# A change to a kernel

A Trainium2 kernel in Tile for eight cores. Each change is traced through the code before it is run; then its result is given, and at the end why.

## The inputs

From the reference program:

~~~python
kernel_name = 'mk_xattn_ffn_d1_seqx_r4_1a51a3'
~~~

The reference program's inputs, by name, type and shape, before any split over the cores:

~~~text
x: bfloat16 [4, 512, 512]
ctx_2048: bfloat16 [4, 512, 512]
L0_xattn_Wh: bfloat16 [4, 128, 128]
L0_xattn_wg_w: bfloat16 [512, 512]
L0_xattn_wo_w: bfloat16 [512, 512]
L0_xattn_gn_gamma: bfloat16 [512]
L0_xattn_gn_beta: bfloat16 [512]
L0_ffn_Wg: bfloat16 [16, 512]
L0_ffn_W1: bfloat16 [16, 352, 512]
L0_ffn_W3: bfloat16 [16, 352, 512]
L0_ffn_W2: bfloat16 [16, 512, 352]
L0_ffn_Ws1: bfloat16 [704, 512]
L0_ffn_Ws3: bfloat16 [704, 512]
L0_ffn_Ws2: bfloat16 [512, 704]
~~~

## The kernel

This version passes the check below.

~~~python
import numpy as np
import ml_dtypes
from contextlib import ExitStack
import concourse.bass as bass
from concourse import mybir
from concourse.masks import make_identity
BF = mybir.dt.bfloat16
F32 = mybir.dt.float32
I32 = mybir.dt.int32
ALU = mybir.AluOpType
ACT = mybir.ActivationFunctionType
AX = mybir.AxisListType
ORDERED = {mybir.EngineType.PE, mybir.EngineType.DVE, mybir.EngineType.Activation}
GROUPS = [list(range(8))]
H, HD, S, D, NB = 4, 128, 512, 512, 4
CAP = 64
LN_EPS = 1e-5
GN_EPS = 1e-3
CH = (0, 128, 224)
SCH = (0, 128, 256, 384, 512, 576)
def input_shard_spec():
    e = ("core_a", "core_b", "hbm")
    return {
        "x": (None, e, None),
    }
def decay_table():
    gam = 1.0 - 2.0 ** (-5.0 - np.arange(H, dtype=np.float64))
    idx = np.arange(S, dtype=np.float64)
    expo = idx[None, :] - idx[:, None]
    dm = np.where(expo[None] <= 0, gam[:, None, None] ** np.minimum(expo, 0)[None], 0.0)
    dm = dm / np.sqrt(dm.sum(-1))[:, None, :] / np.sqrt(HD)
    t = dm.reshape(H, 8, 32, 2, 4, 128).transpose(1, 5, 0, 4, 3, 2)
    t = np.ascontiguousarray(t).reshape(8, 128, H * 4 * 64)
    odd = np.broadcast_to((np.arange(8) % 2)[:, None, None], (8, 128, 2)) ^ np.array([0, 1])
    return np.concatenate([t, odd], axis=2).astype(ml_dtypes.bfloat16)
def kernel(tc, ins, outs):
    with ExitStack() as es:
        es.enter_context(tc.manual_schedule(engines=ORDERED))
        body(tc, ins, outs[0], es)
def body(tc, ins, out, es):
    nc = tc.nc
    V, A, G, T, SP = nc.vector, nc.scalar, nc.gpsimd, nc.tensor, nc.sync
    mtab = nc.inline_tensor(decay_table(), name="decay_table")
    cp = es.enter_context(tc.sbuf_pool(name="const", bufs=1))
    bg = es.enter_context(tc.sbuf_pool(name="big", bufs=2))
    wk = es.enter_context(tc.sbuf_pool(name="work", bufs=2))
    pp = es.enter_context(tc.psum_pool(name="psum", bufs=7))
    att = ExitStack()
    ap = att.enter_context(tc.sbuf_pool(name="attn", bufs=1))
    pw = es.enter_context(tc.psum_pool(name="psumw", bufs=1))
    def ps(shape, dt=F32):
        return pp.tile(shape, dt, name="ps", tag="ps")
    A.preload_act_table_set("natural_log_exp_and_others")
    epst = cp.tile([128, 2], F32, name="epst")
    V.memset(epst[:, 0:1], LN_EPS)
    V.memset(epst[:, 1:2], GN_EPS)
    wz = cp.tile([128, 512], BF, name="wz")
    V.memset(wz[:], 0.0)
    wps = pw.tile([128, 512], F32, name="wps")
    def warm(n, cols=512):
        for _ in range(n):
            T.matmul(wps[:, 0:cols], lhsT=wz[:, 0:128], rhs=wz[:, 0:cols], start=True, stop=True)
    x_sb = ap.tile([128, 2, D], BF, name="x_sb")
    SP.dma_start(out=x_sb[:], in_=ins["x"][:].rearrange("b (s a) d -> (b s) a d", a=2))
    whT = ap.tile([128, H * HD], BF, name="whT")
    SP.dma_start_transpose(out=whT[:], in_=ins["L0_xattn_Wh"][:].rearrange("h d e -> (h d) e"))
    pid = SP.partition_id()
    gb = ap.tile([8, 128], BF, name="gb")
    SP.dma_start(out=gb[0:4, :], in_=ins["L0_xattn_gn_gamma"][:].rearrange("(k p) -> k p", p=128))
    SP.dma_start(out=gb[4:8, :], in_=ins["L0_xattn_gn_beta"][:].rearrange("(k p) -> k p", p=128))
    ctx = bg.tile([128, NB, 4, D], BF, name="ctx", tag="big")
    for b in range(NB):
        SP.dma_start(out=ctx[:, b], in_=ins["ctx_2048"][b].rearrange("(j p) d -> p j d", p=128))
    wg = ap.tile([128, 4, D], BF, name="wg")
    SP.dma_start(out=wg[:], in_=ins["L0_xattn_wg_w"][:].rearrange("(k p) n -> p k n", p=128))
    mtp = ap.tile([128, H * 4 * 64 + 2], BF, name="mtp")
    SP.dma_start(out=mtp[:], in_=mtab[bass.ds(pid, 1)].rearrange("a p f -> (a p) f"))
    mt = mtp[:, 0:H * 256].rearrange("p (h j s) -> p h j s", h=H, j=4)
    wo = ap.tile([128, 4, D], BF, name="wo")
    SP.dma_start(out=wo[:], in_=ins["L0_xattn_wo_w"][:].rearrange("(k p) n -> p k n", p=128))
    wgT = cp.tile([128, 4, 16], BF, name="wgT")
    SP.dma_start_transpose(out=wgT[:], in_=ins["L0_ffn_Wg"][:])
    ws1T = cp.tile([128, 4, 704], BF, name="ws1T")
    ws3T = cp.tile([128, 4, 704], BF, name="ws3T")
    ws2T = cp.tile([128, 6, D], BF, name="ws2T")
    SP.dma_start_transpose(out=ws1T[:], in_=ins["L0_ffn_Ws1"][:])
    SP.dma_start_transpose(out=ws3T[:], in_=ins["L0_ffn_Ws3"][:])
    SP.dma_start_transpose(out=ws2T[:, 0:5], in_=ins["L0_ffn_Ws2"][:, 0:640])
    SP.dma_start_transpose(out=ws2T[:, 5], in_=ins["L0_ffn_Ws2"][:, 576:704])
    w1T = cp.tile([128, 4, 704], BF, name="w1T")
    w3T = cp.tile([128, 4, 704], BF, name="w3T")
    w2T = cp.tile([128, 3, 2 * D], BF, name="w2T")
    for w, n in ((w1T, "L0_ffn_W1"), (w3T, "L0_ffn_W3")):
        SP.dma_start_transpose(out=w[:], in_=ins[n][bass.ds(pid * 2, 2)].rearrange("e i d -> (e i) d"))
    w2f = ins["L0_ffn_W2"][bass.ds(pid * 2, 2)].rearrange("e d i -> (e d) i")
    SP.dma_start_transpose(out=w2T[:, 0:2], in_=w2f[:, 0:256])
    SP.dma_start_transpose(out=w2T[:, 2], in_=w2f[:, 224:352])
    ident = cp.tile([128, 128], BF, name="ident")
    make_identity(nc, ident[:])
    less = ap.tile([128, 128], BF, name="less")
    G.memset(less[:], -1.0 / D)
    tri = cp.tile([128, 128], BF, name="tri")
    G.memset(tri[:], 1.0)
    G.affine_select(out=tri[:], in_=tri[:], compare_op=ALU.is_gt, fill=0.0, base=0,
                    pattern=[[1, 128]], channel_multiplier=-1)
    G.affine_select(out=tri[:], in_=tri[:], compare_op=ALU.not_equal, fill=-128.0, base=0,
                    pattern=[[1, 128]], channel_multiplier=-1)
    avg = cp.tile([128, 128], BF, name="avg")
    G.memset(avg[:], 1.0 / D)
    slot = cp.tile([128, CAP, 16], BF, name="slot")
    G.iota(slot[:], pattern=[[1, CAP], [0, 16]], base=-128, channel_multiplier=0, allow_small_or_imprecise_dtypes=True)
    gm8 = cp.tile([128, 2, 8], F32, name="gm8")
    V.memset(gm8[:], -1.0)
    def rstd_of(dst, var, eps):
        A.activation(dst, var, ACT.Ln, bias=epst[:, eps:eps + 1])
        A.activation(dst, dst, ACT.Exp, scale=-0.5)
    def moments(src):
        st = wk.tile([128, 6], F32, name="st")
        V.bn_stats(st[:], src)
        mv = wk.tile([128, 2], F32, name="mv")
        V.bn_aggr(mv[:], st[:])
        return mv
    def rstd(mv):
        rs = wk.tile([128, 1], F32, name="rs")
        rstd_of(rs[:], mv[:, 1:2], 0)
        return rs
    warm(9)
    xn = ap.tile([128, 2, D], BF, name="xn")
    mvs = [moments(x_sb[:, a]) for a in range(2)]
    rss = [rstd(mv) for mv in mvs]
    for a in range(2):
        V.tensor_scalar(xn[:, a], x_sb[:, a], mvs[a][:, 0:1], rss[a][:], ALU.subtract, ALU.mult)
    whd = lambda h: whT[:, h * 128:(h + 1) * 128]
    gm = ap.tile([128, H, 128], BF, name="gm")
    wbar = ap.tile([128, H, 128], BF, name="wbar")
    wc = ap.tile([128, H, 128], BF, name="wc")
    p = ps([128, H, 128])
    for h in range(H):
        T.matmul(p[:, h], lhsT=whd(h), rhs=whd(h), start=True, stop=True)
    A.copy(gm[:], p[:])
    xnT = ap.tile([128, 4, 256], BF, name="xnT")
    pt = ps([128, 4, 2, 128], BF)
    for a in range(2):
        for k in range(4):
            T.transpose(pt[:, k, a], xn[:, a, k * 128:(k + 1) * 128], ident[:])
    V.tensor_copy(xnT[:], pt[:].rearrange("p k a t -> p k (a t)"))
    p = ps([128, H, 128])
    p2 = ps([128, H, 128])
    for h in range(H):
        T.matmul(p[:, h], lhsT=whd(h), rhs=less[:], start=True, stop=True)
        T.matmul(p2[:, h], lhsT=whd(h), rhs=ident[:], start=True, stop=False)
        T.matmul(p2[:, h], lhsT=whd(h), rhs=less[:], start=False, stop=True)
    A.copy(wbar[:], p[:])
    A.copy(wc[:], p2[:])
    ctxT = bg.tile([128, NB, H, S], BF, name="ctxT", tag="big")
    def flip_ctx(b):
        for hh in range(2):
            p = ps([128, 2, 4, 128], BF)
            for h in range(2):
                for j in range(4):
                    c0 = (2 * hh + h) * 128
                    T.transpose(p[:, h, j], ctx[:, b, j, c0:c0 + 128], ident[:])
            dst = ctxT[:, b, 2 * hh:2 * hh + 2].rearrange("p h t -> p (h t)")
            src = p[:].rearrange("p h j t -> p (h j t)")
            if hh == 0:
                V.tensor_copy(dst, src)
            else:
                A.copy(dst, src)
    qT = ap.tile([128, H, 256], BF, name="qT")
    wT = ap.tile([128, 4, 256], BF, name="wT")
    wG = ap.tile([128, 4, 256], BF, name="wG")
    wB = ap.tile([128, 4, 256], BF, name="wB")
    gbT = cp.tile([128, 8], F32, name="gbT")
    def queries(hh):
        p = ps([128, 2, 256])
        for h in range(2):
            T.matmul(p[:, h], lhsT=gm[:, 2 * hh + h], rhs=xnT[:, 2 * hh + h], start=True, stop=True)
        A.copy(qT[:, 2 * hh:2 * hh + 2], p[:])
    def gate(kk):
        p = ps([128, 2, 256])
        for k2 in range(2):
            for k in range(4):
                c0 = (2 * kk + k2) * 128
                T.matmul(p[:, k2], lhsT=wg[:, k, c0:c0 + 128], rhs=xnT[:, k], start=k == 0, stop=k == 3)
        A.activation(wT[:, 2 * kk:2 * kk + 2], p[:], ACT.Relu)
    def gate_scale(k):
        V.tensor_scalar(wG[:, k], wT[:, k], gbT[:, k:k + 1], None, ALU.mult)
        V.tensor_scalar(wB[:, k], wT[:, k], gbT[:, 4 + k:5 + k], None, ALU.mult)
    at = ap.tile([128, H, 4, 64], BF, name="at")
    uT = ap.tile([128, H, 256], BF, name="uT")
    def scores(h):
        p = ps([128, 4, 64])
        for j in range(4):
            for b in range(NB):
                T.matmul(p[:, j], lhsT=ctxT[:, b, h, j * 128:(j + 1) * 128],
                         rhs=qT[:, h].rearrange("p (a t) -> p a t", a=2)[:, :, b * 32:(b + 1) * 32],
                         start=b == 0, stop=b == 3)
        tm = wk.tile([128, 4, 64], BF, name="tm")
        A.activation(tm[:], p[:], ACT.Abs)
        tb = wk.tile([128, 4, 64], BF, name="tb")
        V.tensor_tensor(tb[:], tm[:], mt[:, h], ALU.mult)
        V.tensor_scalar(at[:, h], tb[:], 1.0, None, ALU.max)
    def mix(h):
        p = ps([128, 2, 128])
        for b in range(NB):
            for j in range(4):
                T.matmul(p[:, :, b * 32:(b + 1) * 32], lhsT=ctx[:, b, j, h * 128:(h + 1) * 128], rhs=at[:, h, j],
                         start=j == 0, stop=j == 3)
        A.copy(uT[:, h], p[:].rearrange("p a t -> p (a t)"))
    def project(h, a):
        for g in range(H):
            T.matmul(po[a][:, g], lhsT=wc[:, h] if g == h else wbar[:, h], rhs=uT[:, h, a * 128:(a + 1) * 128],
                     start=h == 0 and g == 0, stop=h == 3 and g == 3, skip_group_check=True)
    def shift(a, ks):
        for k in ks:
            T.matmul(px[a][:], lhsT=wB[:, k, a * 128:(a + 1) * 128], rhs=wo[:, k], start=False, stop=False)
    pgb = ps([128, 8], BF)
    T.transpose(pgb[:], gb[:], ident[0:8, 0:8])
    V.tensor_copy(gbT[:], pgb[:])
    px = [ps([128, D]) for _ in range(2)]
    for a in range(2):
        T.matmul(px[a][:], lhsT=ident[:], rhs=x_sb[:, a], start=True, stop=False)
    flip_ctx(0)
    queries(0)
    queries(1)
    for b in range(1, NB):
        flip_ctx(b)
    for h in range(H):
        scores(h)
    gate(0)
    mix(0)
    mix(1)
    gate(1)
    po = [ps([128, H, 128]) for _ in range(2)]
    for a in range(2):
        project(0, a)
    mix(2)
    for k in range(4):
        gate_scale(k)
    for a in range(2):
        project(1, a)
    mix(3)
    for a in range(2):
        project(2, a)
    shift(0, range(4))
    project(3, 0)
    project(3, 1)
    t1 = ap.tile([128, 2, 4, 128], BF, name="t1")
    zT = ap.tile([128, 2, 4, 128], BF, name="zT")
    rv = ap.tile([128, 2, 128], F32, name="rv")
    rb = ap.tile([128, 2, 128], BF, name="rb")
    half = lambda t, a: t[:, :, a * 128:(a + 1) * 128]
    sq = []
    for a in range(2):
        s = wk.tile([128, H, 128], BF, name="sq")
        A.activation(s[:], po[a][:], ACT.Square)
        V.tensor_tensor(t1[:, a], po[a][:], half(wG, a), ALU.mult)
        sq.append(s)
    def variance(a):
        pv = ps([128, 128])
        for g in range(H):
            T.matmul(pv[:], lhsT=avg[:], rhs=sq[a][:, g], start=g == 0, stop=g == 3)
        A.activation(rv[:, a], pv[:], ACT.Ln, bias=epst[:, 1:2])
        A.activation(rb[:, a], rv[:, a], ACT.Exp, scale=-0.5)
        V.tensor_tensor(zT[:, a], t1[:, a], rb[:, a].unsqueeze(1).broadcast_to([128, 4, 128]), ALU.mult)
    def residual(a):
        for k in range(4):
            T.matmul(px[a][:], lhsT=zT[:, a, k], rhs=wo[:, k], start=False, stop=k == 3)
    shift(1, (0, 1))
    variance(0)
    shift(1, (2, 3))
    variance(1)
    residual(0)
    residual(1)
    oddf = cp.tile([128, 2], F32, name="oddf")
    G.tensor_copy(oddf[:], mtp[:, H * 256:H * 256 + 2])
    wgP = cp.tile([128, 4, 8, 2], BF, name="wgP")
    wgt = cp.tile([128, 4, 8, 2], BF, name="wgt")
    wg4 = wgT[:].rearrange("p k (s e) -> p k s e", e=2)
    G.tensor_scalar(wgt[:], wg4, oddf[:, 1:2], None, ALU.mult)
    for e in range(2):
        G.tensor_scalar(wgP[:, :, :, e], wg4[:, :, :, 1 - e], oddf[:, 0:1], None, ALU.mult)
    G.tensor_tensor(wgP[:], wgP[:], wgt[:], ALU.add)
    G.memset(ws2T[0:64, 5], 0.0)
    G.memset(w2T[0:32, 2], 0.0)
    att.close()
    fb = es.enter_context(tc.sbuf_pool(name="spill", bufs=1))
    xn2 = cp.tile([128, 2, D], BF, name="xn2")
    x1 = cp.tile([128, 2, D], F32, name="x1")
    xn2T = cp.tile([128, 4, 256], BF, name="xn2T")
    cw = cp.tile([128, 2, 16], BF, name="cw")
    f = cp.tile([128, 2, 16], BF, name="f")
    rk = cp.tile([128, 2, 16], BF, name="rk")
    rt = lambda n, w: wk.tile([128, w], F32, name=n)
    ex, mk, mx = ([rt(n + str(a), w) for a in range(2)] for n, w in (("ex", 16), ("mk", 16), ("mx", 1)))
    def flip_tokens(a, copy):
        p = ps([128, 4, 128], BF)
        for k in range(4):
            T.transpose(p[:, k], xn2[:, a, k * 128:(k + 1) * 128], ident[:])
        copy(half(xn2T, a), p[:])
    def logits(a):
        pl = ps([128, 16])
        for k in range(4):
            T.matmul(pl[:], lhsT=xn2T[:, k, a * 128:(a + 1) * 128], rhs=wgP[:, k].rearrange("p s e -> p (s e)"),
                     start=k == 0, stop=k == 3)
        return pl
    def top(a, pl):
        V.tensor_reduce(mx[a][:], pl[:], AX.X, ALU.max, negate=True)
        A.activation(ex[a][:], pl[:], ACT.Exp, bias=mx[a][:])
    def route(a):
        exg = ex[a][:].rearrange("p (g e) -> p g e", g=4)
        V.tensor_reduce(gm8[:, a, 0:4], exg, AX.X, ALU.max)
        g8 = rt("g8", 8)
        V.max(g8[:], gm8[:, a])
        V.scalar_tensor_tensor(mk[a][:].rearrange("p (g e) -> p g e", g=4),
                               gm8[:, a, 0:4].unsqueeze(2).broadcast_to([128, 4, 4]), g8[:, 1:2],
                               exg, ALU.is_ge, ALU.mult)
        m8 = rt("m8", 8)
        V.max(m8[:], mk[a][:])
        V.tensor_scalar(f[:, a], mk[a][:], m8[:, 3:4], None, ALU.is_ge)
    def weights(a):
        sm = rt("sm", 1)
        V.tensor_reduce(sm[:], ex[a][:], AX.X, ALU.add)
        rc = rt("rc", 1)
        V.reciprocal(rc[:], sm[:])
        V.scalar_tensor_tensor(cw[:, a], mk[a][:], rc[:], f[:, a], ALU.mult, ALU.mult)
    hs = cp.tile([128, 6, 256], BF, name="hs")
    acc = cp.tile([128, 2, D], F32, name="acc")
    def shared_up(a, i):
        p = ps([128, 2, 2, 128])
        for w, wt in enumerate((ws1T, ws3T)):
            for c in range(2):
                c0 = SCH[2 * i + c]
                for k in range(4):
                    T.matmul(p[:, w, c], lhsT=wt[:, k, c0:c0 + 128], rhs=half(xn2T, a)[:, k],
                             start=k == 0, stop=k == 3)
        return a, i, p
    def shared_act(a, i, p):
        sl = wk.tile([128, 2, 128], BF, name="sl")
        A.activation(sl[:], p[:, 0], ACT.Silu)
        V.tensor_tensor(half(hs, a)[:, 2 * i:2 * i + 2], sl[:], p[:, 1], ALU.mult)
    def shared_down(a):
        p = ps([128, D])
        for c in range(6):
            T.matmul(p[:], lhsT=hs[:, c, a * 128:(a + 1) * 128], rhs=ws2T[:, c], start=c == 0, stop=c == 5)
        V.tensor_tensor(acc[:, a], p[:], x1[:, a], ALU.add)
    over = cp.tile([128, 1], I32, name="over")
    def count_over():
        p = ps([128, 2, 16])
        T.matmul(p[:], lhsT=avg[:], rhs=f[:], start=True, stop=True)
        top = wk.tile([128, 1], F32, name="top")
        V.tensor_reduce(top[:], p[:], AX.XY, ALU.max)
        V.tensor_scalar(over[:], top[:], (CAP + 0.5) / D, None, ALU.is_gt)
    def serve_over():
        n = nc.values_load(over[0:1, 0:1], min_val=0, max_val=1)
        with tc.If(n > 0, preferred_fallthrough_block=False):
            wres = cp.tile([128, 2, 8, 2], F32, name="wres")
            V.scalar_tensor_tensor(wres[:].rearrange("p a s e -> p a (s e)"), rk[:], float(CAP - 128), cw[:],
                                   ALU.is_ge, ALU.mult)
            wex = cp.tile([128, 2, 8, 2], F32, name="wex")
            V.tensor_scalar(wex[:], wres[:], oddf[:, 1:2], None, ALU.mult)
            for e in range(2):
                V.scalar_tensor_tensor(wex[:, :, :, e], wres[:, :, :, 1 - e], oddf[:, 0:1], wex[:, :, :, e],
                                       ALU.mult, ALU.add)
            wcol = wex[:].rearrange("p a s e -> p a (s e)")
            with tc.For_i(0, 16, 1) as i:
                wT13 = []
                for n_, nm in (("L0_ffn_W1", "n1"), ("L0_ffn_W3", "n3")):
                    nat = fb.tile([128, 3, D], BF, name="nat", tag="nat")
                    for c in range(3):
                        SP.dma_start(out=nat[:, c], in_=ins[n_][bass.ds(i, 1), CH[c]:CH[c] + 128]
                                     .rearrange("e i d -> (e i) d"))
                    wt = fb.tile([128, 4, 384], BF, name="wt" + nm)
                    for c in range(3):
                        p = ps([128, 4, 128], BF)
                        for k in range(4):
                            T.transpose(p[:, k], nat[:, c, k * 128:(k + 1) * 128], ident[:])
                        V.tensor_copy(wt[:, :, c * 128:(c + 1) * 128], p[:])
                    wT13.append(wt)
                nat2 = fb.tile([128, 4, 352], BF, name="nat2")
                SP.dma_start(out=nat2[:], in_=ins["L0_ffn_W2"][bass.ds(i, 1)]
                             .rearrange("e (k p) i -> p (e k) i", p=128))
                wt2 = fb.tile([128, 3, D], BF, name="wt2")
                for c in range(3):
                    p = ps([128, 4, 128], BF)
                    for k in range(4):
                        T.transpose(p[:, k], nat2[:, k, CH[c]:CH[c] + 128], ident[:])
                    V.tensor_copy(wt2[:, c], p[:].rearrange("p k d -> p (k d)"))
                G.memset(wt2[0:32, 2], 0.0)
                ho = fb.tile([128, 3, 256], BF, name="ho")
                for c in range(3):
                    p = ps([128, 2, 256])
                    for w in range(2):
                        for k in range(4):
                            T.matmul(p[:, w], lhsT=wT13[w][:, k, c * 128:(c + 1) * 128], rhs=xn2T[:, k],
                                     start=k == 0, stop=k == 3)
                    so = fb.tile([128, 256], BF, name="so")
                    A.activation(so[:], p[:, 0], ACT.Silu)
                    V.tensor_tensor(ho[:, c], so[:], p[:, 1], ALU.mult)
                for a in range(2):
                    p = ps([128, D])
                    for c in range(3):
                        T.matmul(p[:], lhsT=ho[:, c, a * 128:(a + 1) * 128], rhs=wt2[:, c],
                                 start=c == 0, stop=c == 2)
                    V.scalar_tensor_tensor(x1[:, a], p[:], wcol[:, a, bass.ds(i, 1)], x1[:, a],
                                           ALU.mult, ALU.add)
    sel = [cp.tile([128, CAP, 16], BF, name=f"sel{i}") for i in range(2)]
    xs = [cp.tile([128, 8, 4, 128], BF, name=f"xs{i}") for i in range(2)]
    xr = [cp.tile([128, 8, 4, 128], BF, name=f"xr{i}") for i in range(2)]
    def rank(a):
        pr = ps([128, 16])
        T.matmul(pr[:], lhsT=tri[:], rhs=f[:, a], start=True, stop=True)
        V.tensor_copy(rk[:, a], pr[:])
    def select(a):
        V.tensor_tensor(sel[a][:], slot[:], rk[:, a].unsqueeze(1).broadcast_to([128, CAP, 16]), ALU.is_equal)
    def by_slot(t):
        return t[:].rearrange("p c (s e) -> p s e c", e=2)
    def pack(a, k):
        for g in range(2):
            p = ps([128, 4, 128])
            T.matmul(p[:].rearrange("p s (e c) -> p s e c", e=2), lhsT=xn2[:, a, k * 128:(k + 1) * 128],
                     rhs=by_slot(sel[a])[:, 4 * g:4 * g + 4], start=True, stop=True)
            if g == 0 or k == 3:
                A.copy(xs[a][:, 4 * g:4 * g + 4, k], p[:])
            else:
                V.tensor_copy(xs[a][:, 4:8, k], p[:])
    def dispatch(a):
        with tc.collective(replica_groups=GROUPS, shared_outs=[xr[a][:]], sems=1, stream=f"xr{a}") as cc:
            (recv,) = cc.sems
            inc = cc.remote_dma_broadcast_einops(
                xr[a][:].rearrange("p r k c -> p r (k c)"), xs[a][:].rearrange("p s k c -> p s (k c)"),
                remote_sem=recv, rearrange="R p S f -> S p R f")
            cc.wait_inc(recv, inc, acquire=[xr[a][:]])
    ret = [cp.tile([128, 8, 128], BF, name=f"ret{i}") for i in range(2)]
    def weigh(a):
        sw = wk.tile([128, CAP, 16], BF, name="sw")
        V.tensor_tensor(sw[:], sel[a][:], cw[:, a].unsqueeze(1).broadcast_to([128, CAP, 16]), ALU.mult)
        sw2 = wk.tile([128, 8, 2, CAP], BF, name="sw2")
        G.tensor_copy(sw2[:], by_slot(sw))
        return sw2
    def weigh_flip(a, sw2):
        p = ps([128, 8, 128], BF)
        for r in range(8):
            T.transpose(p[:, r], sw2[:, r].rearrange("p e c -> p (e c)"), ident[:])
        V.tensor_copy(ret[a][:], p[:])
    def picked(a, e, k):
        base = xr[a][:, 0, k]
        lead = tuple(base.ap[0])
        if e == 0:
            return bass.AP(base.tensor, base.offset, [lead, (1024, 4), (512 + CAP, 2), (1, CAP)])
        return bass.AP(base.tensor, base.offset + 512, [lead, (1024, 4), (CAP - 512, 2), (1, CAP)])
    def up(a, e):
        hT = wk.tile([128, 3, 512], BF, name="hT", bufs=3)
        for c in range(3):
            pa = []
            for w in (w1T, w3T):
                p = ps([128, 512])
                for k in range(4):
                    c0 = e * 352 + CH[c]
                    T.matmul(p[:].rearrange("p (j q c) -> p j q c", q=2, c=CAP), lhsT=w[:, k, c0:c0 + 128],
                             rhs=picked(a, e, k), start=k == 0, stop=k == 3)
                pa.append(p)
            sl = wk.tile([128, 512], BF, name="sle")
            A.activation(sl[:], pa[0][:], ACT.Silu)
            V.tensor_tensor(hT[:, c], sl[:], pa[1][:], ALU.mult)
        return hT
    ys = [cp.tile([128, 1, 8, D], BF, name="ys0"), cp.tile([128, 2, 8, D // 2], BF, name="ys1")]
    def down(a, e, hT, cb=0):
        n = ys[a].shape[3]
        for j in range(4):
            p = ps([128, n])
            for c in range(3):
                T.matmul(p[:], lhsT=hT[:, c, j * 128:(j + 1) * 128],
                         rhs=w2T[:, c, e * D + cb * n:e * D + (cb + 1) * n], start=c == 0, stop=c == 2)
            A.copy(ys[a][0:64, cb, 2 * j + e], p[0:64])
            V.tensor_copy(ys[a][64:128, cb, 2 * j + 1 - e], p[64:128])
    rcv = bg.tile([128, 2, 8 * D], BF, name="rcv", tag="big")
    fa = bg.tile([128, 2, 8 * D], BF, name="fa", tag="big")
    fin = [cp.tile([128, D], BF, name=f"fin{i}") for i in range(2)]
    def block(t, a, cb):
        n = ys[a].shape[3]
        return t[:, a, cb * 8 * n:(cb + 1) * 8 * n].rearrange("p (r f) -> p r f", r=8)
    def to_owner(a, cb=0):
        dst = block(rcv, a, cb)
        with tc.collective(replica_groups=GROUPS, shared_outs=[dst], sems=1, stream=f"rcv{a}{cb}") as cc:
            (recv,) = cc.sems
            inc = cc.remote_dma_broadcast_einops(dst, ys[a][:, cb], remote_sem=recv, rearrange="R p S f -> S p R f")
            cc.wait_inc(recv, inc, acquire=[dst])
    def finish(a, cb=0):
        n = ys[a].shape[3]
        src, dst, cols = block(rcv, a, cb), block(fa, a, cb), slice(cb * n, (cb + 1) * n)
        p = ps([128, n])
        for r in range(8):
            T.matmul(p[:], lhsT=ret[a][:, r], rhs=src[:, r], start=r == 0, stop=r == 7)
        V.tensor_tensor(fin[a][:, cols], p[:], acc[:, a, cols], ALU.add)
        with tc.collective(replica_groups=GROUPS, shared_outs=[dst], sems=1, stream=f"fa{a}{cb}") as cc:
            (recv,) = cc.sems
            inc = cc.remote_dma_broadcast_einops(dst, fin[a][:, cols], remote_sem=recv, repeat="R p f -> S p R f")
            cc.wait_inc(recv, inc, acquire=[dst])
    def store(a, cb=0):
        n = ys[a].shape[3]
        src = block(fa, a, cb)
        return [(SP if b % 2 == 0 else A).dma_start(
            out=out[b].rearrange("(r s a) d -> a s r d", a=2, s=32)[a][:, :, cb * n:(cb + 1) * n],
            in_=src[b * 32:(b + 1) * 32]) for b in range(NB)]
    def normalise(a, mv, rs):
        nb = rt("nb", 1)
        V.scalar_tensor_tensor(nb[:], mv[:, 0:1], -1.0, rs[:], ALU.mult, ALU.mult)
        A.activation(xn2[:, a], px[a][:], ACT.Identity, bias=nb[:], scale=rs[:])
    mv = moments(px[0][:])
    normalise(0, mv, rstd(mv))
    mv = moments(px[1][:])
    rs = rstd(mv)
    warm(4)
    flip_tokens(0, V.tensor_copy)
    normalise(1, mv, rs)
    warm(2)
    pl = logits(0)
    top(0, pl)
    flip_tokens(1, A.copy)
    A.copy(x1[:, 0], px[0][:])
    u = [shared_up(0, 0)]
    route(0)
    pl = logits(1)
    u.append(shared_up(0, 1))
    rank(0)
    top(1, pl)
    select(0)
    A.copy(x1[:, 1], px[1][:])
    route(1)
    u.append(shared_up(0, 2))
    for k in range(4):
        pack(0, k)
    dispatch(0)
    rank(1)
    select(1)
    count_over()
    for i in range(3):
        shared_act(*u[i])
    for a in range(2):
        weights(a)
    u = [shared_up(1, i) for i in range(2)]
    for k in range(4):
        pack(1, k)
    dispatch(1)
    u.append(shared_up(1, 2))
    for i in range(3):
        shared_act(*u[i])
    serve_over()
    sw = [weigh(a) for a in range(2)]
    h0 = up(0, 0)
    h1 = up(0, 1)
    weigh_flip(0, sw[0])
    down(0, 0, h0)
    down(0, 1, h1)
    to_owner(0)
    shared_down(0)
    weigh_flip(1, sw[1])
    h0 = up(1, 0)
    finish(0)
    h1 = up(1, 1)
    store(0)
    down(1, 0, h0, 0)
    down(1, 1, h1, 0)
    to_owner(1, 0)
    down(1, 0, h0, 1)
    down(1, 1, h1, 1)
    to_owner(1, 1)
    shared_down(1)
    warm(4)
    finish(1, 0)
    finish(1, 1)
    store(1, 0)
    store(1, 1)
~~~

## The check

Each version is built for the chip and then run in the instruction-level simulator with its race detector on. The run must end, and the outputs must be finite and agree with the reference within bounds. A version can fail by a data race, a semaphore race, a deadlock, NaN or inf, wrong values, a read of memory that it has not written, or a refusal by the build. The simulator fills memory that was never written with NaN and refuses most reads of bytes that still belong to an earlier tile. Tile gives a tile its slot at its first write; tiles of one tag take their slots in the order in which the code first writes them, while other ready work may be reordered; a deadlock over slots is found when the kernel is built.

## Change 1, to the kernel above

~~~diff
--- before.py
+++ after.py
@@ -71,11 +71,11 @@
     ctx = bg.tile([128, NB, 4, D], BF, name="ctx", tag="big")
     for b in range(NB):
         SP.dma_start(out=ctx[:, b], in_=ins["ctx_2048"][b].rearrange("(j p) d -> p j d", p=128))
-    wg = ap.tile([128, 4, D], BF, name="wg")
-    SP.dma_start(out=wg[:], in_=ins["L0_xattn_wg_w"][:].rearrange("(k p) n -> p k n", p=128))
     mtp = ap.tile([128, H * 4 * 64 + 2], BF, name="mtp")
     SP.dma_start(out=mtp[:], in_=mtab[bass.ds(pid, 1)].rearrange("a p f -> (a p) f"))
     mt = mtp[:, 0:H * 256].rearrange("p (h j s) -> p h j s", h=H, j=4)
+    wg = ap.tile([128, 4, D], BF, name="wg")
+    SP.dma_start(out=wg[:], in_=ins["L0_xattn_wg_w"][:].rearrange("(k p) n -> p k n", p=128))
     wo = ap.tile([128, 4, D], BF, name="wo")
     SP.dma_start(out=wo[:], in_=ins["L0_xattn_wo_w"][:].rearrange("(k p) n -> p k n", p=128))
     wgT = cp.tile([128, 4, 16], BF, name="wgT")
@@ -162,7 +162,7 @@
                     T.transpose(p[:, h, j], ctx[:, b, j, c0:c0 + 128], ident[:])
             dst = ctxT[:, b, 2 * hh:2 * hh + 2].rearrange("p h t -> p (h t)")
             src = p[:].rearrange("p h j t -> p (h j t)")
-            if hh == 0:
+            if hh == 0 or b == NB - 1:
                 V.tensor_copy(dst, src)
             else:
                 A.copy(dst, src)
@@ -242,7 +242,6 @@
     mix(3)
     for a in range(2):
         project(2, a)
-    shift(0, range(4))
     project(3, 0)
     project(3, 1)
     t1 = ap.tile([128, 2, 4, 128], BF, name="t1")
@@ -266,11 +265,13 @@
     def residual(a):
         for k in range(4):
             T.matmul(px[a][:], lhsT=zT[:, a, k], rhs=wo[:, k], start=False, stop=k == 3)
+    shift(0, (0, 1))
+    variance(0)
+    shift(0, (2, 3))
+    variance(1)
     shift(1, (0, 1))
-    variance(0)
+    residual(0)
     shift(1, (2, 3))
-    variance(1)
-    residual(0)
     residual(1)
     oddf = cp.tile([128, 2], F32, name="oddf")
     G.tensor_copy(oddf[:], mtp[:, H * 256:H * 256 + 2])
@@ -507,6 +508,7 @@
         nb = rt("nb", 1)
         V.scalar_tensor_tensor(nb[:], mv[:, 0:1], -1.0, rs[:], ALU.mult, ALU.mult)
         A.activation(xn2[:, a], px[a][:], ACT.Identity, bias=nb[:], scale=rs[:])
+    scrap = cp.tile([128, 1], F32, name="scrap")
     mv = moments(px[0][:])
     normalise(0, mv, rstd(mv))
     mv = moments(px[1][:])
@@ -521,32 +523,31 @@
     A.copy(x1[:, 0], px[0][:])
     u = [shared_up(0, 0)]
     route(0)
+    rank(0)
     pl = logits(1)
+    top(1, pl)
+    A.activation(scrap[:], epst[:, 0:1], ACT.Silu)
     u.append(shared_up(0, 1))
-    rank(0)
-    top(1, pl)
     select(0)
-    A.copy(x1[:, 1], px[1][:])
     route(1)
-    u.append(shared_up(0, 2))
     for k in range(4):
         pack(0, k)
     dispatch(0)
     rank(1)
     select(1)
     count_over()
-    for i in range(3):
+    A.copy(x1[:, 1], px[1][:])
+    for i in range(2):
         shared_act(*u[i])
     for a in range(2):
         weights(a)
-    u = [shared_up(1, i) for i in range(2)]
     for k in range(4):
         pack(1, k)
     dispatch(1)
-    u.append(shared_up(1, 2))
-    for i in range(3):
+    u = [shared_up(0, 2)] + [shared_up(1, i) for i in range(3)]
+    serve_over()
+    for i in range(4):
         shared_act(*u[i])
-    serve_over()
     sw = [weigh(a) for a in range(2)]
     h0 = up(0, 0)
     h1 = up(0, 1)
~~~

### Trace

1. The diff, in order.
 - The `mtp` load moves ahead of the `wg` load on SP. Same tiles, same shapes.
 - `flip_ctx(3)` evacuates its second half with `V.tensor_copy` instead of `A.copy`. PSUM tag `ps`, destination `ctxT[:, 3, 2:4]`.
 - `shift(0, range(4))` leaves its place before `project(3, 0)`. The tail becomes shift(0,(0,1)), variance(0), shift(0,(2,3)), variance(1), shift(1,(0,1)), residual(0), shift(1,(2,3)), residual(1). Banks of `px[0]` and `px[1]`.
 - New tile `scrap` [128,1] F32 in `const`, written by a Silu of `epst[:, 0:1]`.
 - In the routing part, `rank(0)` goes before `logits(1)`, `top(1, pl)` before the second `shared_up`, and `A.copy(x1[:, 1], px[1][:])` after `count_over()`. `shared_up(0, 2)` moves after `dispatch(1)`.
 - Activations run as `range(2)` and later `range(4)`, and `serve_over()` now stands between the last four `shared_up` calls and their `shared_act` calls.

2. Loads. `mtp` needs `pid`, which `SP.partition_id()` produced earlier; `wg` needs nothing from `mtp`. Readers `gate` and `scores` come later through the same names, so tile tracking makes them wait for the DMA. Neither load is a transpose. Closed.

3. `flip_ctx(3)`. Source is a bf16 PSUM tile holding transposes, destination bf16 SBUF. The Trainium skill's PSUM page lets VectorE read any dtype at element alignment, and hh=0 already has this shape. Two VectorE copies in a row release two `ps` slots in turn, each after its own eight transposes. For b=0..2 the branch is unchanged. No cycle: neither copy waits on ScalarE.

4. Does `px[0]` still receive all its terms? Start is `lhsT=ident[:], rhs=x_sb[:, a], start=True, stop=False`. Then come shift k=0,1, shift k=2,3 and residual k=0..3 with `stop=k == 3`: 1+4+4 matmuls, as before. `px[1]` gets start, k=0,1, k=2,3, then its residual: also nine. Could a start elsewhere clear its bits? Each `ps` tile is padded to a bank, so `pv`, which starts its own group, has another bank. Matmuls complete in program order, so accumulation is preserved. `wB` is written by `gate_scale` for all four k earlier than either shift.

5. Slots in this tail: px 2, po 2, then pv up to 2, six of seven. `po[a]` is read by Square and the `t1` multiply, neither of which waits for a later PE instruction. `variance(1)` waits for `sq[1]` from ScalarE, queued before variance(0)'s Ln. `residual(0)` waits for `zT[:, 0]`, whose inputs are `t1` and `rb[:, 0]`, both ahead. No circle.

6. `scrap`: `epst[:, 0:1]` is memset at the start; the output is SBUF F32 and nobody reads it. Is there room? In bytes per partition, padded to 32:
 - const 114,432, which includes xs 16,384, xr 16,384, ys 16,384, the six large weight tiles 34,816, x1 and acc 8,192.
 - big 2 x 16,384 = 32,768.
 - work 2 x 8,288 plus hT 3 x 3,072 = 25,792.
 - attn 38,944; `spill` at 17,152 opens after `att.close()` and fits inside that.
 Sum 211,936; with `scrap` 211,968. The usable 208 KiB is about 212,800, so about 850 remain. It fits.

7. Does the early Silu leave a wrong table for an Exp? `top(1, pl)` issues its Exp before it. After it ScalarE runs copies, then Silu, and no Ln or Exp follows. The skill's ScalarE page says a load is put before each activation that needs one, so even a mixed order would be right.

8. Routing order. PE: shared_up(0,0), rank(0) matmul, logits(1), shared_up(0,1), packs. rank(0) needs `f[:, 0]` from `route(0)`, written just before in the text. DVE: route(0), `rk[:, 0]` copy, top(1)'s reduce, select(0), route(1), pack copies. ScalarE: top(0)'s Exp, token flip, `x1[:, 0]`, top(1)'s Exp, Silu, pack copies. `select(0)` reads `rk[:, 0]` after its write. route(1) needs `ex[1]`, produced by an earlier ScalarE instruction. Every wait points backwards.

9. Slots there, with `px[1]` now held longer. At `pack(0, 0)`: px[1], u[0], u[1] = 3 held, so four slots circulate for the eight pack tiles, each released by a copy queued right behind it. rank(1) and `count_over` take one tile each, released by DVE. Then `A.copy(x1[:, 1], px[1][:])` and two `shared_act` free three slots. At `pack(1, *)` none is held for long.

10. Four tiles held across `serve_over()`: does its loop starve? The list `u` holds (0,2), (1,0), (1,1), (1,2): 4 banks; three remain. One trip writes 3+3+3+3+2 = 14 `ps` tiles, one at a time, each consumed by a DVE or ScalarE instruction in the same trip. If slots rotated strictly, the fourth tile would land on a held one and hang. But `px` itself stays allocated while dozens of other `ps` tiles pass, more than seven, so free slots are taken, not a fixed ring. The first, middle and last trips are alike and need one or two of three. The held matmuls were issued before the branch, so nothing inside depends on later `shared_act`.

11. Data in `serve_over`: it reads `rk`, `cw`, `xn2T`, `x1`, `oddf`. `cw` comes from `weights` for both a, `rk[:, 1]` from rank(1), and `x1[:, 1]` from the moved copy, all before it. `shared_act` touches only `sl`, `hs` and the held banks; `x1` is next read by `shared_down`, after the branch.

12. Is `hs` complete? First pair: (0,0), (0,1). Then four: (0,2), (1,0), (1,1), (1,2). Chunks 0..5 for both halves are written before `shared_down(0)` and `shared_down(1)`. `shared_up` returns (a, i, p), matching `shared_act(*u[i])`. Collectives keep their order and streams.

13. Weighing. The riskiest new access is the set of four PSUM tiles read by `shared_act` after the conditional loop. The line `A.activation(sl[:], p[:, 0], ACT.Silu)` reads tiles not yet released, and three slots suffice inside. SBUF is tight but fits. No fault was met, and the forecast is a pass.

Verdict before the run: it passes the check (chance of passing: 90 in 100).

### Result

The version deadlocked.

~~~text
concourse.bass_interp.DeadlockException: Deadlock detected!
Tile ps_945 (needed by I-921, BassTileConditionalBlock from kernel.py::357) is waiting for a slot of tag 'ps' (without tag= or offset=, a tile's tag is its name) of pool 'psum' (bufs=7); only 4 of that tag's slots are held (by ps_839, ps_856, ps_873, ps_890), but this control-flow block can't start until as many are free as its body uses.
If the tiles on a line above must be live at the same time, raise bufs= for their tag or give some of them another tag.
Core 0, ins I-1056, InstActivation from kernel.py::341 deadlocked waiting for instruction I-921, BassTileConditionalBlock from kernel.py::357 to start in instruction I-1056
Core 0, ins I-1057, InstTensorTensor from kernel.py::342 deadlocked waiting for instruction I-1056, InstActivation from kernel.py::341 to complete in instruction I-1057
Core 0, ins I-1057, InstTensorTensor from kernel.py::342 deadlocked waiting for instruction I-921, BassTileConditionalBlock from kernel.py::357 to start in instruction I-1057
Core 0, ins I-1059, InstActivation from kernel.py::341 deadlocked waiting for instruction I-1056, InstActivation from kernel.py::341 to start in instruction I-1059
Core 0, ins I-1060, InstTensorTensor from kernel.py::342 deadlocked waiting for instruction I-1059, InstActivation from kernel.py::341 to complete in instruction I-1060
Core 0, ins I-1060, InstTensorTensor from kernel.py::342 deadlocked waiting for instruction I-1057, InstTensorTensor from kernel.py::342 to start in instruction I-1060
Core 0, ins I-1062, InstActivation from kernel.py::341 deadlocked waiting for instruction I-1059, InstActivation from kernel.py::341 to start in instruction I-1062
Core 0, ins I-1063, InstTensorTensor from kernel.py::342 deadlocked waiting for instruction I-1060, InstTensorTensor from kernel.py::342 to start in instruction I-1063
Core 0, ins I-1065, InstActivation from kernels/tile_o
~~~

## Trying a fix

The message's first line says that `ps_945` is needed by I-921, the conditional block at line 357, which cannot start until as many `ps` slots are free as its body uses. Held are ps_839, ps_856, ps_873 and ps_890, likely the four tiles of `u`; 7 - 4 leaves 3. Their readers are in `shared_act`, which the change places after `serve_over()`. ScalarE keeps its order, so I-1056 (line 341) waits for I-921 to start, while I-921 waits for slots that only those readers release. The moved `serve_over()` closed the circle; the message is cut after I-1065. Trace step 10 took slots inside the block one by one. A repair must release all four tiles first. Moving the call behind the `range(4)` loop does so and keeps every other new order; this is the only conditional.

~~~diff
--- before.py
+++ after.py
@@ -546,7 +546,7 @@
     dispatch(1)
     u = [shared_up(0, 2)] + [shared_up(1, i) for i in range(3)]
-    serve_over()
     for i in range(4):
         shared_act(*u[i])
+    serve_over()
     sw = [weigh(a) for a in range(2)]
     h0 = up(0, 0)
~~~

With the call behind the loop, every earlier `ps` tile has its last reader queued before the block, `px[1]` included, so all seven slots can become free. The four `shared_up` tiles are released by `shared_act`, which needs nothing from the block. No tile is added; the SBUF total stays at 211,968 of about 212,800 bytes. The remaining risk is a fault in the other moved lines that this deadlock hid; recounting their orders shows none. Chance of passing: 93 in 100.

The patched version passed the check.

The run confirms that no slot deadlock remains and that the moved lines together pass; it ran in the simulator, not on a chip, and tests no hunk alone. The patch cures the fault and gives up only the new place of `serve_over()` ahead of the four `shared_act` calls. "A repair must release all four tiles first" is not shown: the message asks only that as many slots be free as the body uses, and it does not print that number. It also offers more `bufs=` or another tag, but `ps` with seven slots and `wps` with one fill the eight PSUM banks, so slots for a new tag would have to come out of these. "Likely the four tiles of `u`" was a reading that the held counts bear out.

## Why change 1 failed

The deciding rule is in the message: a control-flow block needs its whole demand of `ps` slots free before it starts. The message does not print that number; the refusal shows only that it exceeds three. In the first passing kernel all `shared_act` calls ran before `serve_over()`, so no `ps` tile had to stay held across it.

On a chip. The build stops while the instructions are being ordered, so no program exists and nothing reaches a chip.

The trace in hindsight. Step 10 stood at the right place with the right counts (4 held, 3 free, 14 written) and closed it wrongly. It said that the loop takes tiles "one at a time" and that the trips "need one or two of three". That assumes the slots are taken as the block runs; they must be free before it starts. It also asked only whether anything inside depends on the later `shared_act`, never whether `shared_act` could run before the block to free its banks. `for i in range(4)` printed below `serve_over()`, with ScalarE and VectorE in `ORDERED`, shows that it could not.

The step's other test, a fixed ring against free slots, addressed a different rule. Step 13 repeated "three slots suffice inside". Step 8's order holds for its own region, but no step applied that check to the block's demand for slots. The SBUF sum in step 6 recounts correctly, and the pass of the patched version agrees with it.

To carry over. When a change leaves a control-flow block between the writing of tiles and their last reads, count the slots of each tag that those tiles hold across the block and require the block's whole demand on that tag (for tiles first written inside it, and never more than all its slots) to be free beforehand, since releases ordered behind the block cannot come first.
